# A change to a kernel

A Trainium2 kernel in raw Bass. Each change is traced through the code before it is run; then its result is given, and at the end why.

## The inputs

From the reference program:

~~~python
kernel_name = 'mk_xattn_seq_d2_seqx_r4_15ef7e'
~~~

The reference program's inputs, by name, type and shape:

~~~text
x: float32 [2, 512, 512]
ctx_2048: float32 [2, 1024, 512]
mask_Bx1xSxS2_ff0: float32 [2, 1, 512, 1024]
L0_xattn_Wq: float32 [512, 512]
L0_xattn_bq: float32 [512]
L0_xattn_Wk: float32 [512, 128]
L0_xattn_bk: float32 [128]
L0_xattn_Wv: float32 [512, 128]
L0_xattn_bv: float32 [128]
L0_xattn_Wo: float32 [512, 512]
L0_xattn_bo: float32 [512]
L0_xattn_gamma: float32 [512]
L0_xattn_beta: float32 [512]
L1_xattn_ln1_scale: float32 [512]
L1_xattn_ln1_offset: float32 [512]
L1_xattn_wq1: float32 [512, 2048]
L1_xattn_bq1: float32 [2048]
L1_xattn_wk1: float32 [512, 2048]
L1_xattn_bk1: float32 [2048]
L1_xattn_wv1: float32 [512, 2048]
L1_xattn_bv1: float32 [2048]
L1_xattn_wo1: float32 [2048, 512]
L1_xattn_bo1: float32 [512]
L1_xattn_bias_k1: float32 [1, 1, 16, 128]
L1_xattn_bias_v1: float32 [1, 1, 16, 128]
L1_xattn_ln2_scale: float32 [512]
L1_xattn_ln2_offset: float32 [512]
L1_xattn_wq2: float32 [512, 2048]
L1_xattn_bq2: float32 [2048]
L1_xattn_wk2: float32 [512, 2048]
L1_xattn_bk2: float32 [2048]
L1_xattn_wv2: float32 [512, 2048]
L1_xattn_bv2: float32 [2048]
L1_xattn_wo2: float32 [2048, 512]
L1_xattn_bo2: float32 [512]
L1_xattn_bias_k2: float32 [1, 1, 16, 128]
L1_xattn_bias_v2: float32 [1, 1, 16, 128]
L1_xattn_ln_mlp_scale: float32 [512]
L1_xattn_ln_mlp_offset: float32 [512]
L1_xattn_w_fc1: float32 [512, 2048]
L1_xattn_b_fc1: float32 [2048]
L1_xattn_w_fc2: float32 [2048, 512]
L1_xattn_b_fc2: float32 [512]
~~~

## The kernel

This version passes the check below. Parts that the changes do not touch are left out, as marked.

~~~python
from contextlib import ExitStack
import numpy as np
import concourse.bass as bass
from concourse import mybir
F32 = mybir.dt.float32
F32R = mybir.dt.float32r
BF16 = mybir.dt.bfloat16
F16 = mybir.dt.float16
ALU = mybir.AluOpType
ACT = mybir.ActivationFunctionType
AX = mybir.AxisListType
P = 128
B, L, S, D = 2, 512, 1024, 512
CT, LT, ST = D // P, L // P, S // P
# ... lines 15 to 22 left out
assert HD == 16
EPS0, EPS1 = 1e-6, 1e-5
Q_ORDER = (0, 0, 1, 1, 0, 2)
K_ORDER = (0, 1, 0, 1, 2, 0)
STACK = HD * len(Q_ORDER)
KVP = KVH // 2
UNIT = 2 * GROUPS
UNITS0 = KVP * LT
STEPS0 = UNITS0 * UNIT
RING = 2 * GROUPS
STEPS = 2 * LT
P_Q = (2, 3, 4, 5)
ROWS_OF_UNIT = (0, 0, 0, 1, 1, 1, 2, 1, 1, 2, 1, 1, 2, 1, 1, 1)
assert sum(ROWS_OF_UNIT) == LAYERS * PAIRS and len(ROWS_OF_UNIT) == UNITS0
U_PROJ0, U_MLP = 6, 2 * FPAIRS
U_B = U_PROJ0 + LT + U_MLP
M_K0, M_K1, M_V, M_START0 = (0, 1), (2, 3), (4, 5), 6
S_Q0, S_Q1, S_V2, S_V3, S_T, M_START = 0, 1, 2, 7, (3, 5, 8, 10), 12
V2, V3, PV0, Q0, K0, OUT0 = 0, 1, 2, 3, (4, 5), (6, 7, 8, 9)
Q1, K1, PV1, OUT1, V, M_PAIR = 10, (11, 13), 12, (14, 15, 16, 17), (18, 19), 20
L_V2, L_V3, L_PV0, L_T0, L_T1, L_OUT0, L_T2, L_T3 = 0, 1, 2, 3, 5, (7, 8, 9, 10), 11, 13
L_K0, L_PV1, L_OUT1, L_K1, L_V, M_LAST = (15, 17), 16, (18, 19, 20, 21), (22, 23), (24, 25), 26
E_V2, E_V3, E_PV0, E_T0, E_T1, E_OUT0, E_T2, E_T3 = 0, 1, 2, 3, 5, (7, 8, 9, 14), 10, 12
E_PV1, E_OUT1, M_END = 15, (16, 17, 18, 19), 20
M_S = [M_START0, M_START0 + M_START - 2 + PAIRS * M_PAIR - M_PAIR + M_LAST]
M_LOOP = [m + M_START - 2 for m in M_S]
M_TAIL = [m + (PAIRS - 1) * M_PAIR for m in M_LOOP]
M_B = M_TAIL[-1] + M_END
RING1 = 4
F_Q0, F_K0, F_Q1, F_K1 = 0, (1, 2), 3, (4, 5)
FS_K0, FS_K1, FS_Q0, FS_Q1 = (0, 1), (2, 3), 4, 5
F_PAIR, V_PAIR = 6, 4
X_LAYER = HEADS - 2
QK_B = 1 + LAYERS * PAIRS + FPAIRS // 2
V_B = LAYERS * PAIRS
VO_B = 2 * LAYERS * PAIRS + FPAIRS
ROWS = 2 + LAYERS
TURNS = 1 + LAYERS
TURN_ORDER = (2, 3, 0, 1)
PASSES = ((0, 0), (0, 1), (1, 0))
def build(nc, d):
    with ExitStack() as ctx:
        sems = {}
# ... lines 66 to 72 stand in the diff
            made = []
            for i in range(n):
                made.append(nc.alloc_sbuf_tensor_at(name if n == 1 else f"{name}{i}", shape, dt, offset=at[0]))
                at[0] += (size + 31) // 32 * 32
            return made[0] if n == 1 else made
        ctxT = sb("ctxT", [P, CT, S], F32R, 2)
        hT = sb("hT", [P, CT, L], F32R, 2)
        aT0 = nc.alloc_sbuf_tensor_at("aT0", [P, KVP, L], F32, offset=at[0] - 2 * CT * L * 4)
        w0o = nc.alloc_sbuf_tensor_at("w0o", [P, KVP, D], F32, offset=at[0] - CT * L * 4)
        bvr = nc.alloc_sbuf_tensor_at("bvr", [LAYERS * PAIRS, 2, 256], F32, offset=at[0])
        x_res = sb("x_res", [P, LT, D], F32)
        row = sb("row", [P, D], F32)
        stg_qk = sb("stg_qk", [P, 2, CT * 256], F32)
        tmp_lo = nc.alloc_sbuf_tensor_at("tmp_lo", [P, 512], F32, offset=at[0])
        stg_vo = sb("stg_vo", [P, 2, D], F32)
        bv_row = sb("bv_row", [P, 256], F32)
        ident = sb("ident", [P, P], F32)
        zero = sb("zero", [P, 1], F32)
        cols = sb("cols", [P, LAYERS * 4 * HEADS], F32)
        lnc = sb("lnc", [P, (LAYERS + 1) * 2 * CT], F32)
        cols0 = sb("cols0", [P, 5], F32)
        cols0q = sb("cols0q", [P, 4], F32)
        ones = sb("ones", [P, P], F32)
        colf = sb("colf", [P, F // P], F32)
        bv0 = sb("bv0", [P, P], F32)
# ... lines 98 to 103 stand in the diff
        v32 = sb("v32", [P, ST, KVH, 2 * HD], F32)
        mask = sb("mask", [P, LT, S], F32)
        loop0 = at[0]
        sm = sb("sm", [P, S], F32, 2)
        p0 = sb("p0", [P, S], F32, 2)
        pt0 = sb("pt0", [P, ST, P], F32, RING)
        small_at = at[0]
        nm0 = sb("nm0", [P, 2], F32)
        z0 = sb("z0", [P, 2, UNIT], F32)
        rz0 = sb("rz0", [P, 2, UNIT], F32)
        r0 = sb("r0", [P, UNIT, HD], F32, 2)
        rb0 = sb("rb0", [P, P], F32, 2)
        small_end = at[0]
        wob = sb("wob", [P, 2, D], F32, 2)
        acc = sb("acc", [P, LAYERS, D], F32)
        ends = [at[0]]
        at[0] = loop0
        w0q = sb("w0q", [P, CT, D], F32R, 2)
        w0kv = sb("w0kv", [P, CT, 256], F32R, 2)
        inputs_at = at[0] + 4096
        at[0] = inputs_at
        st_ctx = sb("st_ctx", [P, CT, S], F32)
        st_x = sb("st_x", [P, CT, L], F32)
        parts_at = at[0]
        st_kv = sb("st_kv", [P, CT, 256], F32)
        ends.append(at[0])
        at[0] = parts_at
        parts = sb("parts", [P, 3, 512], BF16, 3)
# ... lines 132 to 138 stand in the diff
        projected_at = at[0]
        kT = [sb(f"kT{h}_", [P, S], F32R, 2) for h in range(2)]
        qT = [sb(f"qT{h}_", [P, L], F32R, 2) for h in range(2)]
        v = sb("v", [P, ST, 256], F32R, 2)
        p = sb("p", [P, S], F32, 2)
# ... lines 144 to 150 stand in the diff
        pext = sb("pext", [P, STEPS], F32)
        sums = sb("sums", [P, STEPS], F32)
        z = sb("z", [P, STEPS], F32)
        r = sb("r", [P, STEPS], F32)
        ends.append(at[0])
        at[0] = turned_at
        h_tok = sb("h_tok", [P, LT, D], F32)
        h_fea = sb("h_fea", [P, CT, L], F32)
        at[0] = projected_at
        g = sb("g", [P, L], F32, 2)
        gT = [[sb(f"gT{k}{i}_", [P, L], F32R, 2) for i in range(2)] for k in range(2)]
        at[0] = max(at[0], loop0)
        wo_even = sb("wo_even", [P, 2, D], F32R, 2)
        assert at[0] <= turned_at
        w2 = (wo_even, wo)
        assert max(ends) <= nc.sbuf_usable_end, (max(ends), nc.sbuf_usable_end)
        ps_s = [ctx.enter_context(nc.psum_tensor(f"ps_s{i}", [P, S], F32)) for i in range(2)]
        ps_t = [ctx.enter_context(nc.psum_tensor(f"ps_t{i}", [P, 512], F32)) for i in range(2)]
        ps_m = [ctx.enter_context(nc.psum_tensor(f"ps_m{i}", [P, 512], F32)) for i in range(2)]
        ring1 = [*ps_t, *ps_m]
        scr_k = nc.dram_tensor("scr_k", [2, P, 3, 512], BF16, kind="Internal").ap()
        scr_bv = nc.dram_tensor("scr_bv", [LAYERS * PAIRS, 256], F32, kind="Internal").ap()
        scr_q = nc.dram_tensor("scr_q", [4, P, 3, 512], BF16, kind="Internal").ap()
        const_in = sem("const_in")
        xres_in, kv_in, ctx_in, x_in = sem("xres_in"), sem("kv_in"), [sem(f"ctx_in{c}") for c in range(CT)], sem("x_in")
        mask_in, mask_rest, row_in, rows0_in = sem("mask_in"), sem("mask_rest"), sem("row_in"), sem("rows0_in")
        qk_in, vo_in, bv_in = sem("qk_in"), sem("vo_in"), sem("bv_in")
        scr_k_out, scr_q_out, stack_in, stack_rest = sem("scr_k_out"), sem("scr_q_out"), sem("stack_in"), sem("stack_rest")
        out_done = sem("out_done")
        const_made, zero_made = sem("const_made"), sem("zero_made")
        in_hi = sem("in_hi")
        kv_lo, ctx_lo, x_lo = sem("kv_lo"), sem("ctx_lo"), sem("x_lo")
        cols_scaled = sem("cols_scaled")
        wide_done = sem("wide_done")
        qk_hi, qk_lo, w0q_hi, w0q_lo = sem("qk_hi"), sem("qk_lo"), sem("w0q_hi"), sem("w0q_lo")
        vo_hi, vo_lo = sem("vo_hi"), sem("vo_lo")
        bank_filled = sem("bank_filled")
        bank_free = sem("bank_free")
        m_filled, m_free = sem("m_filled"), sem("m_free")
        part_done = sem("part_done")
        v0_filled, v32_even, v32_done = sem("v0_filled"), sem("v32_even"), sem("v32_done")
        s0_filled, max0_done, exp0_done = sem("s0_filled"), sem("max0_done"), sem("exp0_done")
        t0_filled, t0_copied = [sem(f"t0_filled{q}") for q in range(2)], [sem(f"t0_copied{q}") for q in range(2)]
# ... lines 194 to 213 left out
        g_hi, g_lo, mlp_out = sem("g_hi"), sem("g_lo"), sem("mlp_out")
# ... lines 215 to 243 left out
        def turned_in(x, q, lt):
            return x[:].rearrange("p j (s t n) -> p s j t n", s=ST, t=LT)[:, 4 * q:4 * q + 4, :, lt, :]
# ... lines 246 to 250 left out
        def _(sp):
# ... lines 252 to 264 left out
            def load_vo(use, src):
                sp.wait_ge(vo_lo, use + 1)
                sp.dma_start(stg_vo[:], src).then_inc(vo_in, 16)
# ... lines 268 to 281 left out
            def batch(b, last):
# ... lines 283 to 314 left out
                def load_wv(f):
                    load_vo(b * VO_B + 2 * f, d["wv"][f, :, :].rearrange("p (s n) -> p s n", s=2))
# ... lines 317 to 336 left out
                sp.dma_start(gb[:], d["rows0"].partition_broadcast(P)).then_inc(rows0_in, 16)
# ... lines 338 to 368 left out
                if not last:
                    load_w0q(b + 1)
                for lt in range(LT):
                    sp.wait_ge(out_ready, b * LT + lt + 1)
                    sp.dma_start(d["out"][b, :, lt, :], x_res[:, lt, :]).then_inc(out_done, 16)
                sp.wait_ge(out_done, 16 * LT * (b + 1))
                apart()
            for j in range(4):
                sp.sem_inc(moved_in[j], 16)
            load_kv(0)
            load_ctx(0, range(CT // 2, CT))
            for dst, name in ((cols, "cols"), (cols0, "cols0"), (colf, "colf"), (lnc, "lnc"), (bv0, "bv0"),
                              (bvr, "bv")):
                src = d[name]
                sp.dma_start(dst[:], src.partition_broadcast(P) if name == "bv0" else src).then_inc(const_in, 16)
            load_st_x(0)
            load_w0q(0)
            sp.wait_ge(bv_made, 1)
            sp.dma_start(scr_bv, bvr[:, 0, :]).then_inc(bv_out, 16)
            sp.wait_ge(bv_out, 16)
            apart()
            with sp.Fori(0, B - 1) as b:
                batch(b, False)
            batch(B - 1, True)
        @block.gpsimd
        def _(pool):
            nc.gpsimd.memset(zero[:], 0.0).then_inc(zero_made, 1)
            pool.wait_ge(zero_made, 1)
            nc.gpsimd.memset(ones[:], 1.0)
            nc.gpsimd.memset(ident[:], 0.0).then_inc(const_made, 1)
            pool.wait_ge(const_made, 1)
            nc.gpsimd.affine_select(out=ident[:], in_=ident[:], compare_op=ALU.not_equal, fill=1.0, base=0,
                                    pattern=[[-1, P]], channel_multiplier=1).then_inc(const_made, 1)
            pool.sem_inc(proj_lo, 2)
            pool.sem_inc(qk_lo, 2)
            pool.sem_inc(vo_lo, 1)
            pool.sem_inc(moved_lo, 4)
            pool.sem_inc(row_added, 1)
            def lo(out, x, hi):
                return nc.gpsimd.tensor_tensor(out, x, f32(hi), ALU.subtract)
            def lo_qk(use, slot):
                pool.wait_ge(qk_hi, 2 * use + slot + 1)
                flat = [w[:, slot].rearrange("p c n -> p (c n)") for w in wa]
# ... lines 412 to 419 stand in the diff
            def lo_w0(b, use, w):
                staged = stg_qk[:].rearrange("p s (c n) -> p (s c) n", n=D)
                for i in range(CT):
                    if i == 0:
                        pool.wait_ge(w0q_hi, b + 1)
                    else:
                        pool.wait_ge(qk_hi, 2 * use + 2)
                    n = slice(i * P, (i + 1) * P)
                    lo(w[1][:, :, n], staged[:, :, n], w[0][:, :, n]).then_inc(w0q_lo, 1)
                pool.wait_ge(w0q_lo, CT * (b + 1))
                pool.sem_inc(qk_lo, 2)
            def add_row(of=row):
                nc.gpsimd.tensor_tensor(x_res[:], x_res[:], of[:].unsqueeze(1).to_broadcast([P, LT, D]),
                                        ALU.add).then_inc(row_added, 1)
            def lo_turn(k):
                for i in range(2):
                    pool.wait_ge(h_hi, CT * k + i + 1)
                    c = TURN_ORDER[i]
                    lo(hT[1][:, c, :], h_fea[:, c, :], hT[0][:, c, :]).then_inc(h_lo, 1)
                pool.wait_ge(h_lo, CT * (k + 1))
            def lo_kv(b):
                pool.wait_ge(in_hi, b * (CT + 2) + 1)
                lo(w0kv[1][:], st_kv[:], w0kv[0][:]).then_inc(kv_lo, 1)
            def lo_ctx(b, c):
                pool.wait_ge(in_hi, b * (CT + 2) + 1 + c + 1)
                lo(ctxT[1][:, c, :], st_ctx[:, c, :], ctxT[0][:, c, :]).then_inc(ctx_lo, 1)
            lo_w0(0, 0, w0q)
            def batch(b, last):
                def value_rows(f):
                    y, pr = divmod(f, PAIRS)
                    w, at_bias = wob[f % 2], (4 * y + 3) * HEADS + 2 * pr
                    pool.wait_ge(wob_in[f % 2], 16 * (b * PAIRS + f // 2 + 1))
                    nc.gpsimd.tensor_tensor(w[:], w[:], cols[:, at_bias:at_bias + 2].unsqueeze(2)
                                            .to_broadcast([P, 2, D]), ALU.mult).then_inc(wob_scaled, 1)
                    pool.wait_ge(wob_scaled, b * V_B + f + 1)
                    for s in range(2):
                        nc.gpsimd.tensor_tensor(acc[:, y, :], acc[:, y, :], w[:, s, :], ALU.add).then_inc(acc_done, 1)
                        pool.wait_ge(acc_done, (b * V_B + f) * 2 + s + 1)
                u0 = b * UNITS0
                for u in range(UNITS0):
                    if u == 2:
                        pool.wait_ge(xres_in, 16 * (b + 1))
                        pool.wait_ge(row_in, 16 * (2 * b + 1))
# ... lines 463 to 473 left out
                for y in range(LAYERS):
                    def lo_proj(k):
                        pool.wait_ge(proj_hi, V0 + k + 1)
                        dst = v_tiles(k)
                        lo(dst[1], proj[k % 2][:].rearrange("p (s n) -> p s n", s=2), dst[0]).then_inc(proj_lo, 1)
                    def lo_moved(x, js):
                        for j in js:
                            pool.wait_ge(moved_hi, 4 * x + j + 1)
                            lo(pT[1][:, j, :], f32(pT[1][:, j, :]), pT[0][:, j, :]).then_inc(moved_lo, 1)
# ... lines 483 to 501 left out
                    def pair(pr, first):
                        f = f0 + pr
                        x = x0 + 2 * pr
                        if not first:
# ... lines 506 to 508 left out
                    def body(pr, first):
                        nonlocal V0
                        f, x = pair(pr, first)
                        if not first:
# ... lines 513 to 533 left out
                    lo_o(b * VO_B + 2 * f + 1)
                    for i in range(2):
                        lo_qk(b * QK_B + 2 + f, i)
                    denominators(b * V_B + f, 1)
                    if y + 1 < LAYERS:
                        lo_v(b * VO_B + 2 * f + 2)
                lo_turn(b * TURNS + 2)
                lo_o(b * VO_B + 2 * V_B, w2[0])
                lo_o(b * VO_B + 2 * V_B + 1, w2[1])
                for fp in range(1, FPAIRS - 1):
                    if fp % 2 == 1:
                        lo_qk(b * QK_B + 2 + V_B + fp // 2, 0)
                    lo_o(b * VO_B + 2 * V_B + fp + 1, w2[(fp + 1) % 2])
                    if fp % 2 == 1:
                        lo_qk(b * QK_B + 2 + V_B + fp // 2, 1)
                    if fp == 2:
                        pool.wait_ge(ln_done, (b * 3 + 3) * LT)
                        pool.wait_ge(row_in, 16 * (2 * b + 2))
                    if 2 <= fp < 2 + LT:
                        lt = fp - 2
                        of_row = nc.gpsimd.tensor_tensor(x_res[:, lt, :], x_res[:, lt, :], row[:], ALU.add)
                    if fp == 1 + LT:
                        of_row.then_inc(row_added, 1)
                    if fp == 5 and not last:
                        lo_kv(b + 1)
                        lo_ctx(b + 1, 0)
                if not last:
                    lo_ctx(b + 1, 1)
                    lo_ctx(b + 1, 2)
                    lo_w0(b + 1, (b + 1) * QK_B, w0q)
            with pool.Fori(0, B - 1) as b:
                batch(b, False)
            batch(B - 1, True)
        @block.scalar
        def _(act):
            def copy(out, in_):
                return nc.scalar.activation(out, in_, ACT.Copy)
            def split_w0(use, w, n):
                act.wait_ge(qk_in, 16 * (use + 1))
                staged = stg_qk[:].rearrange("p s (c n) -> p (s c) n", n=D)
                return copy(w[0][:, :, n], staged[:, :, n])
            def split_qk(use, slot):
                act.wait_ge(qk_in, 16 * (use + 1))
# ... lines 577 to 583 stand in the diff
                copy(w[0][:], stg_vo[:]).then_inc(vo_hi, 1)
            def root(k):
                act.wait_ge(var_done, k + 1)
                nc.scalar.activation(lnv[:, 1, :], lnv[:, 0, :], ACT.Sqrt).then_inc(sqrt_done, 1)
            def turn_hi(k):
                for i, c in enumerate(TURN_ORDER):
                    act.wait_ge(h_done, CT * k + i + 1)
                    copy(hT[0][:, c, :], h_fea[:, c, :]).then_inc(h_hi, 1)
            def hi_kv(b):
                act.wait_ge(kv_in, 16 * (b + 1))
                copy(w0kv[0][:], st_kv[:]).then_inc(in_hi, 1)
            def hi_ctx(b, c):
                act.wait_ge(ctx_in[c], 16 * (b + 1))
                copy(ctxT[0][:, c, :], st_ctx[:, c, :]).then_inc(in_hi, 1)
            def hi_x(b):
                act.wait_ge(x_in, 16 * (b + 1))
                nc.scalar.activation(hT[0][:], st_x[:], ACT.Copy, scale=SCALE0).then_inc(in_hi, 1)
            def wide(b, i):
                act.wait_ge(bank_filled, b * U_B + i + 1)
                if i in (3, 4):
                    act.wait_ge(scr_k_out, 32 * (b + 1))
                if i == 5:
                    act.wait_ge(scr_q_out, 16 * (b * 4 + 1))
                nc.scalar.activation(parts[i % 3][:, 0, :], ps_m[i % 2][:], ACT.Identity, scale=1.0,
                                     bias=column0(i)).then_inc(wide_done, 1)
            hi_kv(0)
            for c in range(CT):
                hi_ctx(0, c)
            hi_x(0)
            def batch(b, last):
                act.wait_ge(kv_lo, b + 1)
                act.wait_ge(cols_scaled, 1)
                act.wait_ge(col_done, LAYERS)
                act.wait_ge(mlp_out, b * FPAIRS + 1)
                split_w0(b * QK_B, w0q, slice(0, P)).then_inc(w0q_hi, 1)
                for i in range(2):
                    wide(b, i)
                split_w0(b * QK_B, w0q, slice(P, D)).then_inc(qk_hi, 2)
                for i in range(2, 6):
                    wide(b, i)
                t0 = b * STEPS0
                def exp0(t):
                    u, i = t // UNIT, t % UNIT
# ... lines 627 to 634 left out
                def copied0(t, q):
# ... lines 636 to 638 left out
                    copy(pt0[t % RING][:, 4 * q:4 * q + 4, :], half0(t, q)[:].rearrange("p (s n) -> p s n", s=4))\
# ... lines 640 to 642 left out
                for t in range(STEPS0):
# ... lines 644 to 646 left out
                    if t % UNIT == GROUPS - 1 and t > UNIT:
                        u = t // UNIT - 1
                        act.wait_ge(rb0_filled, b * UNITS0 + u + 1)
                        copy(rb0[u % 2][:], inverse0(u)).then_inc(rb0_done, 1)
                act.wait_ge(rb0_filled, b * UNITS0 + UNITS0)
                copy(rb0[1][:], inverse0(UNITS0 - 1)).then_inc(rb0_done, 1)
                act.wait_ge(row_added, b * ROWS + 2)
                for y in range(LAYERS):
                    act.wait_ge(row1_filled, LAYERS * b + y + 1)
                    copy(rows1[y][:], ps_t[y][:]).then_inc(row1_made, 1)
                for y in range(LAYERS):
                    def hi_proj(n, k):
                        act.wait_ge(m_free, rt + n + RING1 + 1)
                        copy(v_tiles(k)[0], proj[k % 2][:].rearrange("p (s n) -> p s n", s=2)).then_inc(proj_hi, 1)
# ... lines 661 to 670 left out
                    def exp_moved(t, x):
                        act.wait_ge(pb_done, LT * x + t % LT + 1)
                        exp(t)
                    def turned(n, t):
                        for q in range(2):
                            act.wait_ge(m_filled, rt + n + q + 1)
                            copy(turned_in(pT[0], q, t % LT), turned_from(bank1(n + q))).then_inc(t_hi, 1)
                    def hi_moved(x, js):
                        for j in js:
                            act.wait_ge(moved_in[j], 64 * (x + 1) + 16)
                            copy(pT[0][:, j, :], f32(pT[1][:, j, :])).then_inc(moved_hi, 1)
# ... lines 682 to 684 left out
                    def hi_c(n):
                        act.wait_ge(proj_lo, V0 + V_PAIR + 2)
                        act.wait_ge(m_filled, rt + n + 1)
                        copy(cT[0][:], bank1(n)[:]).then_inc(c_hi, 1)
# ... lines 689 to 713 left out
                    hi_proj(v01[1], 1)
                    exp(0)
                    exp(1)
                    hi_proj(s0 + S_V2, 2)
                    turned(s0 + S_T[0], 0)
                    turned(s0 + S_T[1], 1)
                    exp(2)
                    exp(3)
                    extra_weights(0)
                    hi_proj(s0 + S_V3, 3)
                    turned(s0 + S_T[2], 2)
                    turned(s0 + S_T[3], 3)
                    exp(4)
                    split_qk(b * QK_B + 2 + f0, 0)
                    exp(5)
                    split_qk(b * QK_B + 2 + f0, 1)
                    def body(pr, first):
                        nonlocal T, V0, rt, at_cols
                        f, x = f0 + pr, x0 + 2 * pr
                        it = b * V_B + f
                        T, V0 = it * STEPS, it * V_PAIR
                        rt = b * M_B + pr * M_PAIR
                        n = M_LOOP[y]
                        at_cols = y * 4 * HEADS + pr * 2 + 2
                        if not first:
                            hi_moved(x - 1, (3,))
                            exp_moved(4, x)
                            hi_proj(n + V2, 2)
                            exp_moved(5, x)
                            hi_proj(n + V3, 3)
                        else:
                            hi_c(n + PV0)
                        exp_moved(6, x)
                        if not first:
                            split_qk(b * QK_B + 2 + f, 0)
                            split_qk(b * QK_B + 2 + f, 1)
                        exp_moved(7, x)
                        extra_weights(1)
                        split_o(b * VO_B + 2 * f + 1)
                        if not first:
                            hi_c(n + PV0)
                        hi_column(n + Q0, 0, 0, q_all(0))
                        hi_column(n + K0[0], 1, 0, k_half(0, 0))
# ... lines 757 to 768 stand in the diff
                        hi_c(n + PV1)
                        exp_moved(11, x + 1)
                        extra_weights(0)
                        hi_column(n + K1[1], 1, 1, k_half(1, 1))
                        hi_moved(x + 1, (0, 1))
                        hi_proj(n + V[0], 0)
                        hi_moved(x + 1, (2,))
                        hi_proj(n + V[1], 1)
                    body(0, True)
                    with act.Fori(1, PAIRS - 1) as pr:
                        body(pr, False)
                    f, x = f0 + PAIRS - 1, x0 + X_LAYER
                    it = b * V_B + f
                    T, V0, rt = it * STEPS, it * V_PAIR, b * M_B
                    n = M_TAIL[y]
                    more = y + 1 < LAYERS
                    at_cols = (y + 1) * 4 * HEADS
                    hi_moved(x - 1, (3,))
                    exp_moved(4, x)
                    hi_proj(n + L_V2, 2)
                    exp_moved(5, x)
                    hi_proj(n + L_V3, 3)
                    split_o(b * VO_B + 2 * f + 1)
                    for i in range(2):
                        split_qk(b * QK_B + 2 + f, i)
                    hi_c(n + (L_PV0 if more else E_PV0))
                    turned(n + (L_T0 if more else E_T0), 4)
                    exp(6)
                    turned(n + (L_T1 if more else E_T1), 5)
                    exp(7)
                    extra_weights(1)
                    if more:
                        split_v(b * VO_B + 2 * f + 2)
                    turned(n + (L_T2 if more else E_T2), 6)
                    turned(n + (L_T3 if more else E_T3), 7)
                    if more:
                        hi_column(n + L_K0[0], 1, 0, k_half(0, 0))
                    hi_c(n + (L_PV1 if more else E_PV1))
                    if more:
                        hi_column(n + L_K0[1], 1, 0, k_half(0, 1))
                root(b * ROWS + 3)
                turn_hi(b * 3 + 2)
                split_o(b * VO_B + 2 * V_B, w2[0])
                def gelu(fp):
# ... lines 813 to 817 left out
                    for i in range(2):
                        act.wait_ge(bank_free, b * U_B + U_B - U_MLP + 2 * fp + i + 3)
                        copy(gT[fp % 2][i][0][:], g[i][:]).then_inc(g_hi, 1)
# ... lines 821 to 844 left out
        def _(pe):
# ... lines 846 to 879 left out
            with pe.Fori(0, B) as b:
# ... lines 881 to 956 left out
                def values0(t, i):
# ... lines 958 to 964 left out
                    for st in (2 * i, 2 * i + 1):
                        for gr in range(GROUPS):
                            mm = nc.tensor.matmul(unit0(u)[gr * 2 * HD:(gr + 1) * 2 * HD, :],
                                                  v32[:, st, kv, :], pt0[(t + gr) % RING][:, st, :],
                                                  start=e == 0 and st == 0, stop=e == 1 and st == ST - 1)
# ... lines 970 to 978 left out
                scores0(3)
                for t in range(1, STEPS0):
                    turned0(t)
                    if t + 3 == STEPS0 // KVP:
                        pe.wait_ge(stack_rest, 16 * 30 * (b + 1))
                    if t + 3 < STEPS0:
                        scores0(t + 3)
                    if t >= GROUPS and t % 2 == 1:
                        for i in (t % GROUPS - 1, t % GROUPS):
                            values0(t // GROUPS * GROUPS - GROUPS, i)
                for i in range(4):
                    values0(STEPS0 - GROUPS, i)
                pe.wait_ge(acc_done, (b + 1) * V_B * 2)
                for y in range(LAYERS):
                    nc.tensor.matmul(ps_t[y][:], ones[:], acc[:, y, :], start=True, stop=True)\
                        .then_inc(row1_filled, 1)
                n0 = nb + U_PROJ0
                pe.wait_ge(w0o_in, 16 * (b + 1))
                for lt in range(LT):
                    pe.wait_ge(a0_done, u0 + UNITS0 - 1 + (lt > 0))
                    free(n0 + lt)
                    for c in range(KVP):
                        mm = nc.tensor.matmul(ps_m[(lt + 1) % 2][:], aT0[:, c, lt * P:(lt + 1) * P], w0o[:, c, :],
                                              start=c == 0, stop=c == KVP - 1)
                    mm.then_inc(bank_filled, 1)
                for y in range(LAYERS):
                    def free1(n):
                        pe.wait_ge(m_free, rt + n + 1)
                    def freed(n):
                        pe.wait_ge(m_free, rt + n + RING1 + 1)
                    def project(n, slot, h, src, tokens):
                        free1(n)
                        passes(bank1(n)[:], lambda x, c: wa[x][:, slot, c, h * P:(h + 1) * P],
                               lambda q, c: src[q][:, c, tokens], CT).then_inc(m_filled, 1)
                    def project_k(n, h, i):
                        project(n, 1, h, ctxT, slice(i * 512, (i + 1) * 512))
                    def project_q(n, h):
                        project(n, 0, h, hT, slice(0, L))
                    def project_v(n, i, halves=(0, 1)):
                        if halves[0] == 0:
                            free1(n)
                        for s in halves:
# ... lines 1021 to 1027 stand in the diff
                        h, lt = t // LT % 2, t % LT
                        if t >= 2:
                            pe.wait_ge(exp_done, T + t - 1)
                        for n in range(2):
                            mm = passes(ps_s[t % 2][:, n * 512:(n + 1) * 512],
                                        lambda x, c: qT[h][x][:, lt * P:(lt + 1) * P],
                                        lambda q, c: kT[h][q][:, n * 512:(n + 1) * 512], 1)
                        mm.then_inc(s_filled, 1)
                    def turned(n, t):
                        pe.wait_ge(exp_done, T + t + 1)
                        for q in range(2):
                            free1(n + q)
                            for s in range(4):
                                st = 4 * q + s
                                mm = nc.tensor.transpose(bank1(n + q)[:, s * P:(s + 1) * P],
                                                         p[t % 2][:, st * P:(st + 1) * P], ident[:])
                            mm.then_inc(m_filled, 1)
                    def values(n, h, x=None):
                        free1(n)
                        out = bank1(n)[:].rearrange("p (t j n) -> p t j n", t=LT, j=4)
                        for st in range(ST):
                            if st % 2 == 0:
                                if h == 0:
                                    pe.wait_ge(proj_lo, V0 + st // 2 + 3)
                                if x is not None and st == 0:
                                    pe.wait_ge(moved_lo, 4 * x + 8)
                            for i, (a, c) in enumerate(PASSES):
                                mm = nc.tensor.matmul(out, v[a][:, st, h * P:(h + 1) * P],
                                                      pT[c][:, :, st * P:(st + 1) * P]
                                                      .rearrange("p j (t n) -> p t j n", t=LT),
                                                      start=st == 0 and i == 0, stop=st == ST - 1 and i == 2)
                        mm.then_inc(m_filled, 1)
                    def output(ns, h, of, lts):
                        freed(of)
                        for n, lt in zip(ns, lts):
                            free1(n)
                            passes(bank1(n)[:], lambda x, c: cT[x][:, lt * P:(lt + 1) * P],
                                   lambda q, c: wo[q][:, h, :], 1).then_inc(m_filled, 1)
                    f0 = y * PAIRS
                    it = b * V_B + f0
                    x0, h0 = (b * LAYERS + y) * X_LAYER, (b * LAYERS + y) * HEADS
                    T, V0, rt = it * STEPS, it * V_PAIR, b * M_B
                    s0 = M_S[y]
                    if y == 0:
# ... lines 1072 to 1078 left out
                        pe.wait_ge(vo_lo, b * VO_B + 2)
# ... lines 1080 to 1088 left out
                    for mm in normed([bank1(s0 + S_Q0)[:], bank1(s0 + S_Q1)[:]],
                                     [lambda x, c, h=h: wa[x][:, 0, c, h * P:(h + 1) * P] for h in range(2)],
# ... lines 1091 to 1106 left out
                    def body(pr, first):
# ... lines 1108 to 1112 left out
                        if first:
# ... lines 1114 to 1123 left out
                        if not first:
# ... lines 1125 to 1130 left out
                        pe.wait_ge(vo_lo, b * VO_B + 2 * f + 3)
# ... lines 1132 to 1142 left out
                        pe.wait_ge(vo_lo, b * VO_B + 2 * f + 4)
# ... lines 1144 to 1165 left out
                    pe.wait_ge(vo_lo, b * VO_B + 2 * f + 3)
# ... lines 1167 to 1180 left out
                    if more:
                        for i in range(2):
                            project_k(n + L_K1[i], 1, i)
                        pe.wait_ge(vo_lo, b * VO_B + 2 * f + 4)
# ... lines 1185 to 1188 left out
                def hidden(fp):
# ... lines 1190 to 1193 left out
                    ws = [lambda x, c, i=i: wa[x][:, slot, c, i * P:(i + 1) * P] for i in range(2)]
# ... lines 1195 to 1200 left out
                def product(fp):
                    pe.wait_ge(vo_lo, b * VO_B + 2 * V_B + fp + 2)
# ... lines 1203 to 1216 left out
        def _(dve):
# ... lines 1218 to 1234 left out
            def lo_x(b):
                dve.wait_ge(in_hi, (b + 1) * (CT + 2))
                flat = [t.rearrange("p c n -> p (c n)") for t in (hT[1][:], st_x[:], f32(hT[0][:]))]
                nc.vector.scalar_tensor_tensor(out=flat[0], in0=flat[1], scalar=SCALE0, in1=flat[2],
# ... lines 1239 to 1296 left out
            def batch(b, last):
# ... lines 1298 to 1382 left out
                for y in range(LAYERS):
# ... lines 1384 to 1396 left out
                    def maxima(t):
                        i = t % STEPS
                        dve.wait_ge(s_filled, T + t + 1)
                        nc.vector.tensor_reduce(nmx[:, i:i + 1], ps_s[t % 2][:], AX.X, ALU.max, negate=True)\
                            .then_inc(raw_done, 1)
                        dve.wait_ge(raw_done, T + t + 1)
                        nc.vector.tensor_scalar(nm[:, i:i + 1], nmx[:, i:i + 1], 0.0, SCALE1,
                                                ALU.min, ALU.mult).then_inc(nm_done, 1)
# ... lines 1405 to 1409 left out
                    def blocks(t, x):
# ... lines 1411 to 1415 left out
                        nc.vector.transpose(pb[:].rearrange("p a (s n) -> p s a n", s=ST)[:, :, :, lt * 32:(lt + 1) * 32],
# ... lines 1417 to 1439 left out
                    if y == 0:
# ... lines 1441 to 1443 left out
                        for i, (col, op) in enumerate(((mean_var[:, :, 0], sub), (lnv[:, 4, :], ALU.mult))):
                            for lt in range(LT):
                                mm = nc.vector.scalar_tensor_tensor(
                                    out=x_res[:, lt, :], in0=x_res[:, lt, :], scalar=col[:, lt:lt + 1],
                                    in1=gb[:, i, :], op0=op, op1=(ALU.mult, ALU.add)[i])
# ... lines 1449 to 1467 left out
                    lo_column(s0 + S_Q1, FS_Q1, 0, 1, q_all(1))
                    maxima(0)
                    maxima(1)
                    add_bv(s0 + S_V2, 2)
                    maxima(2)
                    turned(s0 + S_T[0], 0, 0)
                    maxima(3)
                    turned(s0 + S_T[1], 1, 0)
                    add_bv(s0 + S_V3, 3)
                    turned(s0 + S_T[2], 2, 0)
                    turned(s0 + S_T[3], 3, 0)
                    maxima(4)
                    blocks(4, x0)
                    maxima(5)
                    blocks(5, x0)
                    dve.wait_ge(row_added, b * ROWS + 3 + y)
                    apart()
                    def body(pr, first):
                        nonlocal it, F0, T, V0, rt, at_cols
                        f, x = f0 + pr, x0 + 2 * pr
                        it = b * V_B + f
                        F0, T, V0, rt = (it + 1) * F_PAIR, it * STEPS, it * V_PAIR, b * M_B + pr * M_PAIR
                        n = M_LOOP[y]
                        at_cols = y * 4 * HEADS + pr * 2 + 2
                        if first:
                            denominators(0)
                            lo_c(n + PV0, 2 * pr)
                        else:
                            maxima(4)
                            add_bv(n + V2, 2)
                            maxima(5)
                            blocks(4, x)
                            add_bv(n + V3, 3)
                            blocks(5, x)
                        maxima(6)
                        maxima(7)
                        blocks(6, x)
                        blocks(7, x)
                        if not first:
                            denominators(0)
                            lo_c(n + PV0, 2 * pr)
                        lo_column(n + Q0, F_Q0, 0, 0, q_all(0))
                        lo_column(n + K0[0], F_K0[0], 1, 0, k_half(0, 0))
# ... lines 1511 to 1518 stand in the diff
                        maxima(10)
                        blocks(10, x + 1)
                        maxima(11)
                        denominators(1)
                        lo_c(n + PV1, 2 * pr + 1)
                        blocks(11, x + 1)
                        lo_column(n + K1[1], F_K1[1], 1, 1, k_half(1, 1))
                        output([n + o for o in OUT1], 1, range(LT))
                        V0 = (it + 1) * V_PAIR
                        dve.wait_ge(bv_in, 16 * (it + 2))
                        add_bv(n + V[0], 0)
                        add_bv(n + V[1], 1)
                    body(0, True)
                    with dve.Fori(1, PAIRS - 1) as pr:
                        body(pr, False)
                    it = b * V_B + f0 + PAIRS - 1
                    F0, T, V0, rt = (it + 1) * F_PAIR, it * STEPS, it * V_PAIR, b * M_B
                    n = M_TAIL[y]
                    more = y + 1 < LAYERS
                    out0, out1 = ([n + o for o in (L_OUT0 if more else E_OUT0)],
                                  [n + o for o in (L_OUT1 if more else E_OUT1)])
                    at_cols = (y + 1) * 4 * HEADS
                    maxima(4)
                    add_bv(n + L_V2, 2)
                    maxima(5)
                    add_bv(n + L_V3, 3)
                    maxima(6)
                    maxima(7)
                    denominators(0)
                    lo_c(n + (L_PV0 if more else E_PV0), HEADS - 2)
                    turned(n + (L_T0 if more else E_T0), 4, LT * 2)
                    turned(n + (L_T1 if more else E_T1), 5, LT * 2)
                    lts = LT if more else LT - 1
                    output(out0[:lts], 0, range(lts))
                    turned(n + (L_T2 if more else E_T2), 6, LT * 2)
                    turned(n + (L_T3 if more else E_T3), 7, LT * 2)
                    if more:
                        lo_column(n + L_K0[0], FS_K0[0], 1, 0, k_half(0, 0))
                    else:
                        output(out0[lts:], 0, range(lts, LT))
                    denominators(1)
                    lo_c(n + (L_PV1 if more else E_PV1), HEADS - 1)
                    if more:
# ... lines 1562 to 1588 left out
def laid_out(inputs):
# ... lines 1590 to 1595 left out
    d = {
        "x": x.reshape(B, LT, P, D).transpose(0, 2, 1, 3),
# ... lines 1598 to 1601 left out
        "w0o": i["L0_xattn_Wo"].reshape(KVP, 2, GROUPS, HD, D).transpose(2, 1, 3, 0, 4).reshape(P, KVP, D),
# ... lines 1603 to 1606 left out
    qkv = np.stack([np.stack([tiles(w).reshape(P, CT, PAIRS, 256).transpose(2, 0, 1, 3) for w in ws], axis=2)
                    for ws in zip(both("wq"), both("wk"), both("wv"))]).reshape(LAYERS * PAIRS, P, 3, CT * 256)
    w1 = tiles(i["L1_xattn_w_fc1"]).reshape(P, CT, FPAIRS // 2, 2, 256).transpose(2, 0, 3, 1, 4)
    d["wqk"] = np.concatenate([qkv[:, :, 0:2], w1.reshape(FPAIRS // 2, P, 2, CT * 256)])
    d["wv"] = qkv[:, :, 2]
    d["wo"] = np.concatenate([w.reshape(-1, 2, P, D).transpose(0, 2, 1, 3) for w in (*both("wo"), i["L1_xattn_w_fc2"])])
# ... lines 1613 to 1616 left out
    norms = [np.stack([i[f"L1_xattn_ln{n}_{w}"].reshape(CT, P).T for w in ("scale", "offset")], axis=1)
# ... lines 1618 to 1621 left out
    d["rows1"] = np.zeros((P, LAYERS, D), np.float32)
# ... lines 1623 to 1625 left out
def kernel(**inputs):
# ... lines 1627 to 1631 left out
    d["out"] = nc.dram_tensor("out", [B, P, LT, D], F32, kind="ExternalOutput").ap()
    build(nc, d)
    got = run_bass_kernel_spmd(nc, [{f"in_{k}": a for k, a in arrays.items()}], core_ids=[0]).results[0]["out"]
    return np.ascontiguousarray(np.asarray(got).reshape(B, P, LT, D).transpose(0, 2, 1, 3).reshape(B, L, D))
~~~

## The check

Each version is built for the chip and then run in the instruction-level simulator with its race detector on. The run must end, and the outputs must be finite and agree with the reference within bounds. A version can fail by a data race, a semaphore race, a deadlock, NaN or inf, wrong values, a read of memory that it has not written, or a refusal by the build. The simulator fills memory that was never written with NaN and refuses most reads of bytes that still belong to an earlier tile.

## Change 1, to the kernel above

~~~diff
--- before.py
+++ after.py
@@ -66,7 +66,7 @@
         def sem(name):
             sems[name] = ctx.enter_context(nc.semaphore(name))
             return sems[name]
-        start = (nc.sbuf_base + 31) // 32 * 32
+        start = (nc.sbuf_base + 127) // 128 * 128
         at = [start]
         def sb(name, shape, dt, n=1):
             size = int(np.prod(shape[1:])) * (2 if dt in (BF16, F16) else 4)
@@ -98,6 +98,7 @@
         stats = sb("stats", [P, LT, 6], F32)
         mean_var = sb("mean_var", [P, LT, 2], F32)
         lnv = sb("lnv", [P, 5, LT], F32)
+        at[0] = (at[0] + 127) // 128 * 128
         region = at[0]
         q_stack = sb("q_stack", [STACK, NH0, L], BF16)
         k_stack = sb("k_stack", [STACK, KVH, S], BF16)
@@ -132,7 +133,10 @@
         assert parts_at >= small_end
         ends.append(at[0])
         at[0] = region
-        wa = sb("wa", [P, 3, CT, 256], F32R, 2)
+        wa = sb("wa", [P, 2, CT, 256], F32R, 2)
+        at[0] += 32
+        wv = sb("wv", [P, CT, 256], F32R, 2)
+        at[0] += 96
         wo = sb("wo", [P, 2, D], F32R, 2)
         proj = sb("proj", [P, 512], F32, 2)
         cT = [nc.alloc_sbuf_tensor_at(f"cT{i}", [P, L], F32R, offset=at[0] - (2 - i) * 2048) for i in range(2)]
@@ -144,7 +148,7 @@
         turned_at = at[0]
         pT = sb("pT", [P, 4, ST * P], F32R, 2)
         pb = sb("pb", [P, 4, ST * P], F32)
-        gb = nc.alloc_sbuf_tensor_at("gb", [P, 2, D], F32, offset=at[0] - 4 * ST * P * 4)
+        gb = nc.alloc_sbuf_tensor_at("gb", [P, 2, D], F32, offset=at[0] - 4 * ST * P * 4 - 256)
         row1 = sb("row1", [P, D], F32)
         nmx = sb("nmx", [P, STEPS], F32)
         nm = sb("nm", [P, STEPS], F32)
@@ -412,8 +416,8 @@
                 lo(flat[1], stg_qk[:, slot, :], flat[0]).then_inc(qk_lo, 1)
             def lo_v(use):
                 pool.wait_ge(vo_hi, use + 1)
-                flat = wa[1][:, 2].rearrange("p c n -> p (c n)"), wa[0][:, 2].rearrange("p c n -> p (c n)")
-                lo(flat[0], stg_vo[:].rearrange("p s n -> p (s n)"), flat[1]).then_inc(vo_lo, 1)
+                flat = [w[:].rearrange("p c n -> p (c n)") for w in wv]
+                lo(flat[1], stg_vo[:].rearrange("p s n -> p (s n)"), flat[0]).then_inc(vo_lo, 1)
             def lo_o(use, w=wo):
                 pool.wait_ge(vo_hi, use + 1)
                 lo(w[1][:], stg_vo[:], w[0][:]).then_inc(vo_lo, 1)
@@ -577,7 +581,7 @@
                 copy(wa[0][:, slot].rearrange("p c n -> p (c n)"), stg_qk[:, slot, :]).then_inc(qk_hi, 1)
             def split_v(use):
                 act.wait_ge(vo_in, 16 * (use + 1))
-                copy(wa[0][:, 2].rearrange("p c n -> p (c n)"), stg_vo[:].rearrange("p s n -> p (s n)"))\
+                copy(wv[0][:].rearrange("p c n -> p (c n)"), stg_vo[:].rearrange("p s n -> p (s n)"))\
                     .then_inc(vo_hi, 1)
             def split_o(use, w=wo):
                 act.wait_ge(vo_in, 16 * (use + 1))
@@ -757,12 +761,14 @@
                         if not first:
                             hi_moved(x, (0,))
                         hi_column(n + K0[1], 1, 0, k_half(0, 1))
-                        hi_moved(x, (0, 1, 2) if first else (1, 2, 3))
+                        hi_moved(x, (0, 1) if first else (1, 2, 3))
                         exp_moved(8, x + 1)
                         hi_column(n + Q1, 0, 1, q_all(1))
                         if first:
+                            hi_moved(x, (2,))
+                        exp_moved(9, x + 1)
+                        if first:
                             hi_moved(x, (3,))
-                        exp_moved(9, x + 1)
                         split_v(b * VO_B + 2 * f + 2)
                         hi_column(n + K1[0], 1, 1, k_half(1, 0))
                         exp_moved(10, x + 1)
@@ -1021,7 +1027,7 @@
                             st = 2 * i + s
                             mm = passes(bank1(n)[:, s * 256:(s + 1) * 256],
                                         lambda x, c: ctxT[x][:, c, st * P:(st + 1) * P],
-                                        lambda q, c: wa[q][:, 2, c, :], CT)
+                                        lambda q, c: wv[q][:, c, :], CT)
                         if halves[-1] == 1:
                             mm.then_inc(m_filled, 1)
                     def scores(t):
@@ -1511,8 +1517,8 @@
                         lo_column(n + K0[1], F_K0[1], 1, 0, k_half(0, 1))
                         output([n + o for o in OUT0], 0, range(LT))
                         maxima(8)
+                        maxima(9)
                         lo_column(n + Q1, F_Q1, 0, 1, q_all(1))
-                        maxima(9)
                         blocks(8, x + 1)
                         lo_column(n + K1[0], F_K1[0], 1, 1, k_half(1, 0))
                         blocks(9, x + 1)
~~~

### Trace

1. Diff hunks in order.
   - `start` is rounded up to 128 instead of 32.
   - `region` is rounded up to 128.
   - `wa` shrinks to two slots, a 32-byte gap is added, `wv` (two tiles) is new, then a 96-byte gap. `wo` and everything after it move.
   - `gb` starts 256 bytes below `pb`.
   - `lo_v`, `split_v` and `project_v` use `wv`.
   - ScalarE, first body: `hi_moved(x, (2,))` moves after the `Q1` column, and `hi_moved(x, (3,))` moves after `exp_moved(9, ...)`.
   - VectorE: `maxima(9)` moves before `lo_column(n + Q1, ...)`.

2. Sizes. The constants give KVP=4, KVH=8, GROUPS=4, NH0=32, LAYERS=2, PAIRS=8, RING=8. Offsets from `region`: `q_stack` 0..32768, `k_stack` ..49152, `v32` ..57344, `mask` ..73728, which is `loop0`. The old `wa` pair took 24576 bytes. The new run is 16384 + 32 + 8192 + 96 = 24704, so later tiles shift by 128. `wo` is 24704..32896, `proj` ..36992, `kT` ..53376, `qT` ..61568, `v` ..77952, `p` ..86144 (`turned_at`), `pT` ..118912, `pb` ..135296, `row1` ..137344, and six 32-byte columns ..137536.

3. Does it fit? Before `region`: `ctxT` 32768, `hT` 16384, `x_res` 8192, `row` 2048, `stg_qk` 8192, `stg_vo` 4096, `bv_row` 1024, `ident` 512, `zero` 32, `cols` 512, `lnc` 96, `cols0` and `cols0q` 64, `ones` 512, `colf` 64, `bv0` 512, and 224 for the statistics. The sum is 75232, rounded to 75264. The end is start + 212800. The Trainium skill (SBUF) gives about 208 KiB usable, 212992 bytes. That leaves under 200 bytes past the DMA scratch for `start`, so a base up to 128 bytes past the scratch fits. The base is not printed; one further past the scratch would trip the assert. This stays a risk.

4. Who fills `wv`? `split_v` writes `wv[0]` from `stg_vo` and increments `vo_hi`. `lo_v` waits `use + 1`, reads `wv[0]` and writes `wv[1]` with `vo_lo`. `project_v` reads `wv[q][:, c, :]`, [128, 256], the same shape as the old slot 2. The waits on `vo_lo` are kept. All printed readers of `wa` use slots 0 and 1. The flattened 1024 elements match `stg_vo` at 2 x 512. Closed for the printed lines.

5. Does `wo` spilling 128 bytes into `k_stack` hurt? Those bytes are kv head 0, needed by early scores only. ScalarE reaches `split_o` after every `exp0`, so all scores have been read. For the next batch, the stacks come from scratch written after `wide`, and `wide` waits on `bank_filled` from PE matmuls issued after the last product. `proj` already lay in `k_stack`. Closed.

6. The MLP tiles: `g` starts at 36992, and `gT` ends at 49280, 128 bytes into `v32`. Next-batch values come from PSUM after PE matmuls that follow the last product in issue order. The skill (TensorE) states that matmuls complete in program order. `wo_even` stays at 73728..81920, below 86144.

7. `p[0]` is 77952..82048 and touches `p0[0]` by 128 bytes. `p[1]` touches `p0[1]` similarly. ScalarE writes `p` after its final `copied0`, whose input is the first half (q=0) of the last transposes of `p0`, the half that reads these 128 bytes. `pT` and `h_tok`/`h_fea` lie over `pt0[0]` to `pt0[3]` and beyond. `h_fea` now reaches 128 bytes into slot 3, last used for t=123. The layer-0 norm needs the output projection, issued after all `values0`. Closed.

8. `gb` now spans 118656..122752. Does it strike something live? `pt0` ends at 122880, where `nm0` begins, so the small tiles remain clear. A plain shift would have reached `nm0` and `z0`. The new overlap is 128 bytes of `pt0[6]` (114688..118784), besides slot 7. The wait before the load is left out, but the old `gb` was exactly slot 7, whose last read is `values0(124, 3)` with gr=3. Slot 6 is read immediately before by the same PE queue. A wait covering slot 7 covers slot 6.

9. `gb` also holds the last 256 bytes of `pT[1]`. The printed reads of `gb` occur in the layer-0 norm on VectorE. The first low halves into `pT[1]` come from VectorE `turned(s0 + S_T[0], 0, 0)`, later on the same queue and dependent on normed projections. Moved DMAs come after `blocks`, later still. `pb` is first written in `blocks(4, x0)`. No write gets ahead of the reads.

10. `h_fea` ends at 86144 + 16384 = 102528, but `inputs_at` is 73728 + 28672 = 102400. The next batch's `st_ctx` therefore overlaps the last 32 tokens of `h_fea` chunk 3, where formerly they only touched. Can the prefetch run during turn 2? Its SP line is left out. If it follows the second MLP `load_vo`, that load needs `vo_lo` from `lo_o(b * VO_B + 2 * V_B, ...)`, issued after `lo_turn` waits `h_lo` at `CT * (k + 1)`, so every `h_fea` read is done. POOL consumes `kv` and `ctx` chunk 0 only at fp 5, which fits a late prefetch. The printed lines show no early one; this is the layout's weakest place.

11. `row1` at 135296..137344 lies in `acc` (133280..137376), as before. `rows1` is copied after PE has read `acc` for that layer, by `row1_filled`. Of the six columns only `nmx` now touches `acc`, and it is written after phase 0. Closed.

12. VectorE swap: can `maxima(9)` block the release of `Q1`? It waits `s_filled` at T+10, and `scores(9)` waits `exp_done` at T+8, i.e. exp 7, already past. Bank use 10 is `Q1`; its release is first needed at use 14, `OUT1[0]`. Uses 11 to 13 need releases 7 to 9, all given by `OUT0` earlier. `m_free` order 10, 11, ... and `raw_done` order 8, 9, 10 are unchanged. `nm[:, 1]` was last read by `extra_weights(0)`, behind which `denominators(0)` on VectorE has already waited.

13. ScalarE move: `moved_hi` still counts j = 0, 1, 2, 3 in order, so POOL's thresholds keep their meaning. Exp 9 needs `maxima(9)` and `pb_done`, not `moved_hi`. The only printed PE wait on moved tiles is `4 * x + 8` in `values`, for `PV1`, bank use 12. A cycle would need PE to issue that before `scores(9)`. PE body lines are left out. `maxima(9)` comes well before `lo_c(n + PV1, ...)`, two score steps later, so a cycle is not indicated. The moved reads keep their `moved_in` waits. In later trips the ScalarE order is unchanged.

14. Ranking: the tight end of SBUF would be certain if the base exceeded 128 bytes past the DMA scratch; the `st_ctx`/`h_fea` overlap is possible only with an early prefetch; a cycle at exp 9 is unlikely. The riskiest new access is the DMA into `gb` over `pt0[6]` and `pT[1]`, closed by PE order in `values0` and the later `turned` on VectorE. No printed line yields a failure, so the forecast is a pass.

Verdict before the run: it passes the check (chance of passing: 71 in 100).

### Result

The version failed with a data race.

~~~text
RaceCondition: Single-core race (core 0)
WRITE(mask_77) without proper synchronization with prior op READ(gT11_1_154) which is PE instruction #7602, but this WRITE is only synchronized with PE instructions through #7554. The current op is SDMA packets on HWDGE queue of SP (qSPDynamicHW) engines 0,1,2,3,4,5,6,7,8,9,10,11,12,13,14,15 (#623 on engine 0).
Prior Instruction I-12736 :  PE Matmult out=[dt.float32@ps_s1_set+512:[[1024, 128], [1, 512]]] in=[dt.float32r@wo0_114_set+512:[[1024, 128], [1, 512]], dt.float32r@gT11_1_154_set+384:[[512, 128], [1, 128]]] start_tensor_calc=False stop_tensor_calc=False tile_size=(128, 128) tile_position=(0, 0)  update:S[mlp_out]++1
Current Instruction I-682 :  SP DMACopy out=[dt.float32@mask_77_set:[[4096, 128], [1, 1024]]] in=[dt.float32@in_mask_set+524288:[[4096, 128], [1, 1024]]] queue=qSPDynamicHW mode=Copy oob_is_err=True cce_op=AluOpType.bypass single_packet=False ant_dge_precooked=True  update:S[mask_in]+=16
~~~

## Trying a fix

The message has the SP DMA of the next batch into `mask` unordered against the PE matmul that reads `gT11_1`; it is synchronized with PE only through #7554, not #7602. Step 6 miscounts `gT`: its eight tiles of 2048 bytes follow `g` (36992..41088) and end at 57472, not 49280. `mask` starts at 57344, so `gT11_1`, at 55424..57472, covers its first 128 bytes. `at[0] += 32` and `at[0] += 96` supply exactly that excess; before them `gT` ended at 57344. The same shift pushes `h_fea` to 102528, past `inputs_at` 102400, into `st_ctx`. A repair must make both pairs disjoint. Dropping both gaps does so at their source; moving `g` and `h_fea` back separately would make new overlaps, and another wait would delay the mask load.

~~~diff
--- before.py
+++ after.py
@@ -135,7 +135,5 @@
         at[0] = region
         wa = sb("wa", [P, 2, CT, 256], F32R, 2)
-        at[0] += 32
         wv = sb("wv", [P, CT, 256], F32R, 2)
-        at[0] += 96
         wo = sb("wo", [P, 2, D], F32R, 2)
         proj = sb("proj", [P, 512], F32, 2)
~~~

Without the gaps `wo` starts at 24576, `gT` ends at 57344 and `h_fea` at 102400, so each only touches its neighbour. `wv` keeps its own tiles, and every later offset stays a multiple of 128 from `region`; the SBUF total falls by 128 bytes. `gb` now starts at 118528 and covers 256 bytes of `pt0[6]` instead of 128, with the same last PE readers. That left-out wait, plus a hidden ordering fault in batch 1, is the remaining risk; a pass is likely. Chance of passing: 89 in 100.

The patched version passed the check.

The pass confirms that without the two gaps the reported race is gone; the patched version was not run on a chip. It cures the fault and gives up only the gaps; no run tested the other hunks one by one. "must make both pairs disjoint" is too strong: an ordering would also serve, and only the `mask` pair was reported. "every later offset stays a multiple of 128" is false: `nm` starts 32 bytes after `nmx`.

## Why change 1 failed

The message's rule decides: a write needs an ordering after earlier reads of its bytes. Before the change `gT` and `mask` only touched, so the code did not have to order the mask load after those reads. A chip can be harmed too: the Trainium skill (architecture overview) calls unsynced concurrent access to one memory a real hazard, and mask values could enter the MLP product.

The trace in hindsight. Step 6 went wrong: "`gT` ends at 49280, 128 bytes into `v32`". It counted four tiles where the nested comprehension makes eight, because each `sb` call has n = 2. The neighbour hit is `mask`, whose start step 2's offsets already gave as 57344. The old end, 36864 + 4096 + 16384, equals that start, so moving `gT` up by 128 bytes while `mask` stayed needed an ordering of the mask load. The step then argued about next-batch values and never asked about the mask DMA.

Step 10's overlap of `h_fea` (to 102528) with `st_ctx` (from 102400) was counted correctly. No run reports it as a race, and in the patched version `h_fea` ends at 102400, so it is gone. Step 3's fear about space did not come true: the version built and ran. Step 14's claim that no printed line yields a failure rests on the miscount. Its choice of the `gb` load as the riskiest new access, and step 10's "the layout's weakest place", missed the pair that raced.

To carry over. When padding shifts tiles laid over another phase's tiles at fixed offsets, recompute the end of every overlaid run, multiplying nested comprehensions by the `n` of each allocation. Wherever two runs come to share bytes that they did not share before, check the ordering of the accesses to those bytes.
